# A change to a kernel

A Trainium2 kernel in raw Bass. Each change is traced through the code before it is run; then its result is given, and at the end why.

## The inputs

From the reference program:

~~~python
kernel_name = 'mk_adaln_ffn_d1_seqx_r8_3508ba'
_drawn_inputs = setup_inputs
def setup_inputs(seed: int=0):
    np.random.seed(seed)
    _w = jnp.asarray
    def _rec_inputs():
        import jax
        import jax.numpy as jnp
        _rk = jax.random.key(seed)
        x = -7.109e-05 + 0.9999 * jax.random.normal(jax.random.fold_in(_rk, 1), (32, 32, 256), jnp.float32)
        _lenS = 32 - jax.random.randint(jax.random.fold_in(_rk, 7), (32,), 0, max(1, 32 // 4) + 1, jnp.int32)
        _lenS2 = 32 - jax.random.randint(jax.random.fold_in(_rk, 8), (32,), 0, max(1, 32 // 4) + 1, jnp.int32)
        itok_B_1_198 = jax.random.randint(jax.random.fold_in(_rk, 11), (32,), 1, 199, jnp.int32)
        return (x, itok_B_1_198)
    x, itok_B_1_198 = _rec_inputs()
    def _L0_cond_setup():
        import jax, jax.numpy as jnp
        import numpy as np
        B, C, T = (128, 32, 256)
        S, D = (200, 32)
        key = jax.random.key(seed)
        k1, k2, k3 = jax.random.split(key, 3)
        x = jax.random.normal(k1, (B, C, T), dtype=jnp.float32)
        conditions = jax.random.randint(k2, (B,), 0, S, dtype=jnp.int64)
        weights = jax.random.normal(k3, (S, C, D), dtype=jnp.float32) / jnp.sqrt(jnp.float32(C))
        return {'x': x, 'conditions': conditions, 'weights': weights}
    _L0_cond_all = _L0_cond_setup()
    _L0_cond_in = {k: v for k, v in _L0_cond_all.items() if k in ('weights',)}
    del _L0_cond_all
    def _L0_ffn_setup():
        import jax, jax.numpy as jnp
        import numpy as np
        TOP_K = 4
        key = jax.random.key(seed)
        ks = jax.random.split(key, 8)
        B, S, D, E, H, HS = (2, 256, 256, 16, 128, 512)
        scaled = lambda k, shape, fan: jax.random.normal(k, shape, jnp.float32) * fan ** (-0.5)
        return {'x': jax.random.normal(ks[0], (B, S, D), jnp.float32), 'w_router': scaled(ks[1], (D, E), D), 'we1': scaled(ks[2], (E, D, H), D), 'we3': scaled(ks[3], (E, D, H), D), 'we2': scaled(ks[4], (E, H, D), H), 'ws1': scaled(ks[5], (D, HS), D), 'ws3': scaled(ks[6], (D, HS), D), 'ws2': scaled(ks[7], (HS, D), HS)}
    _L0_ffn_all = _L0_ffn_setup()
    _L0_ffn_in = {k: v for k, v in _L0_ffn_all.items() if k in ('w_router', 'we1', 'we3', 'we2', 'ws1', 'ws3', 'ws2')}
    del _L0_ffn_all
    return {'x': x, 'itok_B_1_198': itok_B_1_198, 'L0_cond_weights': _L0_cond_in['weights'], 'L0_ffn_w_router': _L0_ffn_in['w_router'], 'L0_ffn_we1': _L0_ffn_in['we1'], 'L0_ffn_we3': _L0_ffn_in['we3'], 'L0_ffn_we2': _L0_ffn_in['we2'], 'L0_ffn_ws1': _L0_ffn_in['ws1'], 'L0_ffn_ws3': _L0_ffn_in['ws3'], 'L0_ffn_ws2': _L0_ffn_in['ws2']}
def setup_inputs(seed=0):
    import zlib
    import numpy as np
    out = dict(_drawn_inputs(seed))
    spreads = {}
    factors = {}
    for name, (base, spread) in spreads.items():
        noise = np.random.default_rng([zlib.crc32(name.encode()), seed]).standard_normal(out[name].shape)
        drawn = base * np.exp(spread * noise) if base else spread * noise
        out[name] = jnp.asarray(drawn.astype(out[name].dtype))
    for name, factor in factors.items():
        out[name] = (out[name] * factor).astype(out[name].dtype)
    return out
~~~

## The kernel

This version passes the check below.

~~~python
from contextlib import ExitStack
import numpy as np
import concourse.bass as bass
from concourse import mybir
ALU = mybir.AluOpType
ACT = mybir.ActivationFunctionType
AX = mybir.AxisListType
F32 = mybir.dt.float32
F32R = mybir.dt.float32r
I32 = mybir.dt.int32
U32 = mybir.dt.uint32
P = 128
TOP_K = 4
def adaln_ffn(nc, x, itok, cond_w, w_router, we1, we3, we2, ws1, ws3, ws2, out):
    B, C, D = x.shape
    S = cond_w.shape[0]
    E, _, H = we1.shape
    HS = ws1.shape[1]
    T = B * C
    KD = D // P
    TT = T // P
    Q = P // C
    HALF = T // 2
    TH = HALF // P
    NSH = HS // H
    UNITS = NSH + E
    WC = 2 * KD * H + D
    SLOTS = 4
    assert NSH == SLOTS and E % SLOTS == 0 and H == P and HALF == 512 and TH == 4
    with ExitStack() as ctx:
        def sb(name, shape, dt=F32):
            return ctx.enter_context(nc.sbuf_tensor(name, shape, dt))
        def sem(name):
            return ctx.enter_context(nc.semaphore(name))
        acc = sb("acc", [P, TT, D])
        itok_all = sb("itok_all", [P, B], I32)
        chan = sb("chan", [P, Q])
        chan_i = sb("chan_i", [P, Q], I32)
        gather_idx = sb("gather_idx", [P, TT], I32)
        cond_g = sb("cond_g", [P, TT, C])
        cond_bd = sb("cond_bd", [P, TT, P])
        y_hi = sb("y_hi", [P, KD, T], F32R)
        y_lo = sb("y_lo", [P, KD, T], F32R)
        wr = sb("wr", [P, KD, E])
        wr_hi = sb("wr_hi", [P, KD, E], F32R)
        wr_lo = sb("wr_lo", [P, KD, E], F32R)
        w_raw = sb("w_raw", [P, SLOTS, WC])
        zeros = sb("zeros", [P, WC])
        w_hi = sb("w_hi", [P, SLOTS, WC], F32R)
        w_lo = sb("w_lo", [P, SLOTS, WC], F32R)
        sil = sb("sil", [P, 2, HALF])
        g = sb("g", [P, 2, HALF])
        g_hi = sb("g_hi", [P, 2, HALF], F32R)
        g_lo = sb("g_lo", [P, 2, HALF], F32R)
        lg = sb("lg", [P, TT, E])
        lmax = sb("lmax", [P, TT])
        prob = sb("prob", [P, TT, E])
        psumv = sb("psumv", [P, TT])
        prec = sb("prec", [P, TT])
        top_v = sb("top_v", [P, TT, 8])
        top_i = sb("top_i", [P, TT, 8], U32)
        top_f = sb("top_f", [P, TT, 8])
        top_s = sb("top_s", [P, TT])
        top_r = sb("top_r", [P, TT])
        iota_i = sb("iota_i", [P, E], I32)
        iota_e = sb("iota_e", [P, E])
        pick = sb("pick", [P, TT, E])
        mask = sb("mask", [P, TT, E])
        cw = sb("cw", [P, E, TT])
        gate_ps = [ctx.enter_context(nc.psum_tensor(f"gate_ps{h}", [P, HALF], F32)) for h in range(2)]
        up_ps = [ctx.enter_context(nc.psum_tensor(f"up_ps{h}", [P, HALF], F32)) for h in range(2)]
        down_ps = [[ctx.enter_context(nc.psum_tensor(f"down_ps{h}{j}", [P, 2, D], F32)) for j in range(2)]
                   for h in range(2)]
        y_ps = [[gate_ps[h], up_ps[h]] for h in range(2)]
        lg_ps = down_ps[1][1]
        x_in = [sem(f"x_in{h}") for h in range(2)]
        itok_in = sem("itok_in")
        wr_in = sem("wr_in")
        iota_done = sem("iota_done")
        idx_done = sem("idx_done")
        gathered = [sem(f"gathered{h}") for h in range(2)]
        bd_zero = sem("bd_zero")
        bd_done = sem("bd_done")
        cond_done = sem("cond_done")
        y_hi_done = sem("y_hi_done")
        y_lo_done = sem("y_lo_done")
        wr_hi_done = sem("wr_hi_done")
        wr_lo_done = sem("wr_lo_done")
        lg_done = sem("lg_done")
        route = sem("route")
        exp_in = sem("exp_in")
        exp_done = sem("exp_done")
        w_in = [sem(f"w_in{k}") for k in range(SLOTS)]
        w_hi_done = sem("w_hi_done")
        w_split = sem("w_split")
        gate_done = sem("gate_done")
        up_done = sem("up_done")
        silu_done = sem("silu_done")
        g_done = sem("g_done")
        g_hi_done = sem("g_hi_done")
        g_lo_done = sem("g_lo_done")
        down_done = sem("down_done")
        added = sem("added")
        out_done = sem("out_done")
        x_tiles = x.rearrange("(g q) c t -> (q c) g t", q=Q)
        out_tiles = out.rearrange("(g q) c t -> (q c) g t", q=Q)
        cond_rows = cond_w.rearrange("s c d -> (s c) d")
        def w13(w, slot, m, k):
            at = (m * KD + k) * H
            return w[:, slot, at:at + H]
        def w2(w, slot):
            return w[:, slot, 2 * KD * H:WC]
        def groups(body):
            def run(eng):
                body(eng, 0, None)
                with eng.Fori(0, E // SLOTS) as i:
                    body(eng, (i + 1) * SLOTS, i * SLOTS)
            return run
        block = ctx.enter_context(nc.Block())
        @block.sync
        def _(sp):
            for h in range(2):
                sp.dma_start(acc[:, TH * h:TH * h + TH, :], x_tiles[:, TH * h:TH * h + TH, :]).then_inc(x_in[h], 16)
            def load(eng, unit, expert):
                for k in range(SLOTS):
                    n = unit + k
                    if expert is None:
                        s1, s3 = (w.rearrange("(k p) (s h) -> s p k h", p=P, h=H)[k] for w in (ws1, ws3))
                        s2 = ws2[k * H:(k + 1) * H, :]
                    else:
                        eng.wait_ge(w_split, n - SLOTS + 1)
                        s1, s3 = (w.rearrange("e (k p) h -> e p k h", p=P)[bass.ds(expert + k, 1)]
                                  .rearrange("e p k h -> (e p) k h") for w in (we1, we3))
                        s2 = we2[bass.ds(expert + k, 1)].rearrange("e h d -> (e h) d")
                    for m, s in enumerate((s1, s3)):
                        dst = w_raw[:, k, m * KD * H:(m + 1) * KD * H].rearrange("p (k h) -> p k h", k=KD)
                        eng.dma_start(dst, s).then_inc(w_in[k], 16)
                    eng.dma_start(w2(w_raw, k), s2).then_inc(w_in[k], 16)
            groups(load)(sp)
            for h in range(2):
                for j in range(2):
                    sp.wait_ge(added, 4 * (UNITS - 1) + 2 * h + j + 1)
                    t = TH * h + 2 * j
                    sp.dma_start(out_tiles[:, t:t + 2, :], acc[:, t:t + 2, :]).then_inc(out_done, 16)
            sp.wait_ge(out_done, 16 * 4)
        @block.gpsimd
        def _(pool):
            pool.iota(chan_i[:, :], pattern=[[-C, Q]], base=0, channel_multiplier=1).then_inc(iota_done, 1)
            pool.wait_ge(iota_done, 1)
            pool.iota(iota_i[:, :], pattern=[[1, E]], base=0, channel_multiplier=0).then_inc(iota_done, 1)
            pool.wait_ge(idx_done, Q)
            for t in range(TT):
                pool.indirect_dma_start(
                    cond_g[:, t, :], None, cond_rows,
                    bass.IndirectOffsetOnAxis(ap=gather_idx[:, t:t + 1], axis=0),
                ).then_inc(gathered[t // TH], 16)
            def split(eng, unit, expert):
                for k in range(SLOTS):
                    n = unit + k
                    eng.wait_ge(w_in[k], 48 * ((unit + SLOTS) // SLOTS) if expert is None else (expert + 2 * SLOTS) * (48 // SLOTS))
                    if expert is not None:
                        eng.wait_ge(down_done, 4 * (n - SLOTS + 1))
                    eng.tensor_tensor(w_hi[:, k, :], w_raw[:, k, :], zeros[:, :], ALU.add).then_inc(w_hi_done, 1)
                    eng.wait_ge(w_hi_done, n + 1)
                    eng.tensor_tensor(w_lo[:, k, :], w_raw[:, k, :], w_hi[:, k, :].bitcast(F32), ALU.subtract).then_inc(w_split, 1)
            pool.wait_ge(bd_zero, 2)
            groups(split)(pool)
        @block.scalar
        def _(act):
            act.dma_start(itok_all[:, :], itok.rearrange("(a b) -> a b", a=1).to_broadcast((P, B))).then_inc(itok_in, 16)
            act.dma_start(wr[:, :, :], w_router.rearrange("(k p) e -> p k e", p=P)).then_inc(wr_in, 16)
            act.wait_ge(wr_in, 16)
            act.activation(wr_hi[:, :, :], wr[:, :, :], ACT.Copy).then_inc(wr_hi_done, 1)
            for h in range(2):
                act.wait_ge(cond_done, h + 1)
                for k in range(KD):
                    act.activation(y_hi[:, k, h * HALF:(h + 1) * HALF], y_ps[h][k][:, :], ACT.Copy).then_inc(y_hi_done, 1)
            act.wait_ge(exp_in, 1)
            act.activation(prob[:, :, :], lg[:, :, :], ACT.Exp).then_inc(exp_done, 1)
            def activations(eng, unit, expert):
                for k in range(SLOTS):
                    for h in range(2):
                        s = (unit + k) * 2 + h
                        first = expert is None and k == 0
                        eng.wait_ge(gate_done, s + 1)
                        if not first:
                            eng.wait_ge(g_done, s - 1)
                        eng.activation(sil[:, h, :], gate_ps[h][:, :], ACT.Silu).then_inc(silu_done, 1)
                        eng.wait_ge(g_done, s + 1)
                        if not first:
                            eng.wait_ge(down_done, 2 * (s - 1))
                        eng.activation(g_hi[:, h, :], g[:, h, :], ACT.Copy).then_inc(g_hi_done, 1)
            groups(activations)(act)
        @block.vector
        def _(dve):
            dve.memset(cond_bd[:, :, :], 0.0).then_inc(bd_zero, 1)
            dve.memset(zeros[:, :], 0.0).then_inc(bd_zero, 1)
            dve.wait_ge(iota_done, 2)
            dve.tensor_copy(chan[:, :], chan_i[:, :]).then_inc(route, 1)
            dve.tensor_copy(iota_e[:, :], iota_i[:, :]).then_inc(route, 1)
            dve.wait_ge(route, 2)
            dve.wait_ge(itok_in, 16)
            for q in range(Q):
                r = slice(q * C, (q + 1) * C)
                dve.tensor_scalar(gather_idx[r, :], itok_all[r, q::Q], float(C), chan[r, q:q + 1], ALU.mult, ALU.add).then_inc(idx_done, 1)
            dve.wait_ge(wr_hi_done, 1)
            dve.tensor_tensor(wr_lo[:, :, :], wr[:, :, :], wr_hi[:, :, :].bitcast(F32), ALU.subtract).then_inc(wr_lo_done, 1)
            dve.wait_ge(bd_zero, 1)
            for h in range(2):
                dve.wait_ge(gathered[h], 16 * TH)
                for q in range(Q):
                    r = slice(q * C, (q + 1) * C)
                    t = slice(TH * h, TH * h + TH)
                    dve.tensor_copy(cond_bd[r, t, r], cond_g[r, t, :]).then_inc(bd_done, 1)
            for h in range(2):
                for k in range(KD):
                    dve.wait_ge(y_hi_done, KD * h + k + 1)
                    r = slice(h * HALF, (h + 1) * HALF)
                    dve.tensor_tensor(y_lo[:, k, r], y_ps[h][k][:, :], y_hi[:, k, r].bitcast(F32), ALU.subtract).then_inc(y_lo_done, 1)
            done = [2]
            def chain(ins):
                done[0] += 1
                ins.then_inc(route, 1)
                dve.wait_ge(route, done[0])
            def over_e(v):
                return v.rearrange("p (t a) -> p t a", a=1).to_broadcast((P, TT, E))
            dve.wait_ge(lg_done, 1)
            lg_v = lg_ps[:, 0, 0:TT * E].rearrange("p (t e) -> p t e", e=E)
            chain(dve.tensor_reduce(lmax[:, :], lg_v, AX.X, ALU.max))
            dve.tensor_tensor(lg[:, :, :], lg_v, over_e(lmax[:, :]), ALU.subtract).then_inc(exp_in, 1)
            dve.wait_ge(exp_done, 1)
            chain(dve.tensor_reduce(psumv[:, :], prob[:, :, :], AX.X, ALU.add))
            chain(dve.reciprocal(prec[:, :], psumv[:, :]))
            chain(dve.tensor_tensor(prob[:, :, :], prob[:, :, :], over_e(prec[:, :]), ALU.mult))
            for t in range(TT):
                chain(dve.max(top_v[:, t, :], prob[:, t, :]))
                chain(dve.max_index(top_i[:, t, :], top_v[:, t, :], prob[:, t, :]))
            chain(dve.tensor_copy(top_f[:, :, :], top_i[:, :, :]))
            chain(dve.tensor_reduce(top_s[:, :], top_v[:, :, 0:TOP_K], AX.X, ALU.add))
            chain(dve.reciprocal(top_r[:, :], top_s[:, :]))
            chain(dve.tensor_scalar(top_r[:, :], top_r[:, :], TOP_K / (TOP_K + 1.0), None, ALU.mult))
            iota_v = iota_e[:, :].rearrange("p (a e) -> p a e", a=1).to_broadcast((P, TT, E))
            for k in range(TOP_K):
                to = mask if k == 0 else pick
                chain(dve.tensor_tensor(to[:, :, :], iota_v, over_e(top_f[:, :, k]), ALU.is_equal))
                if k:
                    chain(dve.tensor_tensor(mask[:, :, :], mask[:, :, :], pick[:, :, :], ALU.add))
            chain(dve.tensor_tensor(mask[:, :, :], mask[:, :, :], prob[:, :, :], ALU.mult))
            chain(dve.tensor_tensor(cw[:, :, :].rearrange("p e t -> p t e"), mask[:, :, :], over_e(top_r[:, :]), ALU.mult))
            def add(eng, unit, expert, k, h):
                s = (unit + k) * 2 + h
                for j in range(2):
                    eng.wait_ge(down_done, 2 * s + j + 1)
                    for i in range(2):
                        t = TH * h + 2 * j + i
                        scale = 1.0 / (TOP_K + 1) if expert is None else \
                            cw[:, bass.ds(expert + k, 1), t:t + 1].rearrange("p a b -> p (a b)")
                        ins = eng.scalar_tensor_tensor(out=acc[:, t, :], in0=down_ps[h][j][:, i, :], scalar=scale,
                                                       in1=acc[:, t, :], op0=ALU.mult, op1=ALU.add)
                    ins.then_inc(added, 1)
            def gates(eng, unit, expert):
                for k in range(SLOTS):
                    for h in range(2):
                        s = (unit + k) * 2 + h
                        first = expert is None and k == 0
                        eng.wait_ge(silu_done, s + 1)
                        eng.wait_ge(up_done, s + 1)
                        if not first:
                            eng.wait_ge(g_hi_done, s - 1)
                            eng.wait_ge(g_lo_done, s - 1)
                        eng.tensor_tensor(g[:, h, :], sil[:, h, :], up_ps[h][:, :], ALU.mult).then_inc(g_done, 1)
                        eng.wait_ge(g_hi_done, s + 1)
                        if not first:
                            eng.wait_ge(down_done, 2 * (s - 1))
                        eng.tensor_tensor(g_lo[:, h, :], g[:, h, :], g_hi[:, h, :].bitcast(F32), ALU.subtract).then_inc(g_lo_done, 1)
                        add(eng, unit, expert, k, h)
            groups(gates)(dve)
        @block.tensor
        def _(pe):
            for h in range(2):
                pe.wait_ge(x_in[h], 16)
                pe.wait_ge(bd_done, Q * (h + 1))
                for t in range(TH * h, TH * h + TH):
                    for k in range(KD):
                        c = (t % TH) * P
                        last = pe.matmul(y_ps[h][k][:, c:c + P], acc[:, t, k * P:(k + 1) * P], cond_bd[:, t, :],
                                         start=True, stop=True)
                last.then_inc(cond_done, 1)
            pe.wait_ge(wr_hi_done, 1)
            pe.wait_ge(wr_lo_done, 1)
            pe.wait_ge(y_hi_done, 2 * KD)
            pe.wait_ge(y_lo_done, 2 * KD)
            for t in range(TT):
                for n, (a, b) in enumerate([(y_hi, wr_hi), (y_lo, wr_hi), (y_hi, wr_lo)]):
                    for k in range(KD):
                        last = pe.matmul(lg_ps[:, 0, t * E:(t + 1) * E], a[:, k, t * P:(t + 1) * P], b[:, k, :],
                                         start=(n == 0 and k == 0), stop=(n == 2 and k == KD - 1))
            last.then_inc(lg_done, 1)
            pairs = [(w_hi, y_hi), (w_hi, y_lo), (w_lo, y_hi)]
            def down(eng, unit, k, h, first):
                s = (unit + k) * 2 + h
                eng.wait_ge(g_hi_done, s + 1)
                eng.wait_ge(g_lo_done, s + 1)
                for j in range(2):
                    if not first:
                        eng.wait_ge(added, 2 * (s - 2) + j + 1)
                    for i in range(2):
                        c = (2 * j + i) * P
                        for n, (a, b) in enumerate([(g_hi, w_hi), (g_hi, w_lo), (g_lo, w_hi)]):
                            last = eng.matmul(down_ps[h][j][:, i, :], a[:, h, c:c + P], w2(b, k), start=(n == 0), stop=(n == 2))
                    last.then_inc(down_done, 1)
            def products(eng, unit, expert):
                for k in range(SLOTS):
                    eng.wait_ge(w_split, unit + k + 1)
                    for h in range(2):
                        s = (unit + k) * 2 + h
                        first = expert is None and k == 0
                        for m, (ps, free, ready) in enumerate([(gate_ps, silu_done, gate_done), (up_ps, g_done, up_done)]):
                            if not first:
                                eng.wait_ge(free, s - 1)
                            n = 0
                            for kd in range(KD):
                                for a, b in pairs:
                                    last = eng.matmul(ps[h][:, :], w13(a, k, m, kd), b[:, kd, h * HALF:(h + 1) * HALF],
                                                      start=(n == 0), stop=(n == 3 * KD - 1))
                                    n += 1
                            last.then_inc(ready, 1)
                        down(eng, unit, k, h, first)
            groups(products)(pe)
    return nc
_INS = ["x", "itok_B_1_198", "L0_cond_weights", "L0_ffn_w_router", "L0_ffn_we1", "L0_ffn_we3", "L0_ffn_we2",
        "L0_ffn_ws1", "L0_ffn_ws3", "L0_ffn_ws2"]
def kernel(**inputs):
    import concourse.bacc as bacc
    from concourse.bass_utils import run_bass_kernel_spmd
    nc = bacc.Bacc("TRN2", target_bir_lowering=False, num_devices=1)
    arrays, args = {}, []
    for name in _INS:
        a = np.ascontiguousarray(inputs[name])
        arrays[f"in_{name}"] = a
        args.append(nc.dram_tensor(f"in_{name}", a.shape, mybir.dt.from_np(a.dtype), kind="ExternalInput").ap())
    out = nc.dram_tensor("out", inputs["x"].shape, F32, kind="ExternalOutput").ap()
    adaln_ffn(nc, *args, out)
    return run_bass_kernel_spmd(nc, [arrays], core_ids=[0]).results[0]["out"]
~~~

## The check

Each version is built for the chip and then run in the instruction-level simulator with its race detector on. The run must end, and the outputs must be finite and agree with the reference within bounds. A version can fail by a data race, a semaphore race, a deadlock, NaN or inf, wrong values, a read of memory that it has not written, or a refusal by the build. The simulator fills memory that was never written with NaN and refuses most reads of bytes that still belong to an earlier tile.

## Change 1, to the kernel above

~~~diff
--- before.py
+++ after.py
@@ -26,6 +26,8 @@
     UNITS = NSH + E
     WC = 2 * KD * H + D
     SLOTS = 4
+    EXP_STEP = 3
+    LEAD = 2
     assert NSH == SLOTS and E % SLOTS == 0 and H == P and HALF == 512 and TH == 4
     with ExitStack() as ctx:
         def sb(name, shape, dt=F32):
@@ -66,7 +68,7 @@
         iota_e = sb("iota_e", [P, E])
         pick = sb("pick", [P, TT, E])
         mask = sb("mask", [P, TT, E])
-        cw = sb("cw", [P, E, TT])
+        cw = sb("cw", [P, UNITS, TT])
         gate_ps = [ctx.enter_context(nc.psum_tensor(f"gate_ps{h}", [P, HALF], F32)) for h in range(2)]
         up_ps = [ctx.enter_context(nc.psum_tensor(f"up_ps{h}", [P, HALF], F32)) for h in range(2)]
         down_ps = [[ctx.enter_context(nc.psum_tensor(f"down_ps{h}{j}", [P, 2, D], F32)) for j in range(2)]
@@ -91,6 +93,8 @@
         exp_in = sem("exp_in")
         exp_done = sem("exp_done")
         w_in = [sem(f"w_in{k}") for k in range(SLOTS)]
+        lead_hi = sem("lead_hi")
+        lead_split = sem("lead_split")
         w_hi_done = sem("w_hi_done")
         w_split = sem("w_split")
         gate_done = sem("gate_done")
@@ -155,14 +159,17 @@
                     bass.IndirectOffsetOnAxis(ap=gather_idx[:, t:t + 1], axis=0),
                 ).then_inc(gathered[t // TH], 16)
             def split(eng, unit, expert):
-                for k in range(SLOTS):
+                for k in range(LEAD if expert is None else 0, SLOTS):
                     n = unit + k
                     eng.wait_ge(w_in[k], 48 * ((unit + SLOTS) // SLOTS) if expert is None else (expert + 2 * SLOTS) * (48 // SLOTS))
                     if expert is not None:
                         eng.wait_ge(down_done, 4 * (n - SLOTS + 1))
-                    eng.tensor_tensor(w_hi[:, k, :], w_raw[:, k, :], zeros[:, :], ALU.add).then_inc(w_hi_done, 1)
+                    lead = LEAD if expert is None and k == LEAD else 0
+                    if lead:
+                        eng.wait_ge(lead_split, LEAD)
+                    eng.tensor_tensor(w_hi[:, k, :], w_raw[:, k, :], zeros[:, :], ALU.add).then_inc(w_hi_done, 1 + lead)
                     eng.wait_ge(w_hi_done, n + 1)
-                    eng.tensor_tensor(w_lo[:, k, :], w_raw[:, k, :], w_hi[:, k, :].bitcast(F32), ALU.subtract).then_inc(w_split, 1)
+                    eng.tensor_tensor(w_lo[:, k, :], w_raw[:, k, :], w_hi[:, k, :].bitcast(F32), ALU.subtract).then_inc(w_split, 1 + lead)
             pool.wait_ge(bd_zero, 2)
             groups(split)(pool)
         @block.scalar
@@ -171,17 +178,24 @@
             act.dma_start(wr[:, :, :], w_router.rearrange("(k p) e -> p k e", p=P)).then_inc(wr_in, 16)
             act.wait_ge(wr_in, 16)
             act.activation(wr_hi[:, :, :], wr[:, :, :], ACT.Copy).then_inc(wr_hi_done, 1)
-            for h in range(2):
+            for k in range(LEAD):
+                act.wait_ge(w_in[k], 48)
+                act.activation(w_hi[:, k, :], w_raw[:, k, :], ACT.Copy).then_inc(lead_hi, 1)
+            def round_y(h):
                 act.wait_ge(cond_done, h + 1)
                 for k in range(KD):
                     act.activation(y_hi[:, k, h * HALF:(h + 1) * HALF], y_ps[h][k][:, :], ACT.Copy).then_inc(y_hi_done, 1)
-            act.wait_ge(exp_in, 1)
-            act.activation(prob[:, :, :], lg[:, :, :], ACT.Exp).then_inc(exp_done, 1)
+            round_y(0)
             def activations(eng, unit, expert):
                 for k in range(SLOTS):
                     for h in range(2):
                         s = (unit + k) * 2 + h
                         first = expert is None and k == 0
+                        if expert is None and s == 1:
+                            round_y(1)
+                        if expert is None and s == EXP_STEP:
+                            eng.wait_ge(exp_in, 1)
+                            eng.activation(prob[:, :, :], lg[:, :, :], ACT.Exp).then_inc(exp_done, 1)
                         eng.wait_ge(gate_done, s + 1)
                         if not first:
                             eng.wait_ge(g_done, s - 1)
@@ -193,8 +207,6 @@
             groups(activations)(act)
         @block.vector
         def _(dve):
-            dve.memset(cond_bd[:, :, :], 0.0).then_inc(bd_zero, 1)
-            dve.memset(zeros[:, :], 0.0).then_inc(bd_zero, 1)
             dve.wait_ge(iota_done, 2)
             dve.tensor_copy(chan[:, :], chan_i[:, :]).then_inc(route, 1)
             dve.tensor_copy(iota_e[:, :], iota_i[:, :]).then_inc(route, 1)
@@ -203,20 +215,31 @@
             for q in range(Q):
                 r = slice(q * C, (q + 1) * C)
                 dve.tensor_scalar(gather_idx[r, :], itok_all[r, q::Q], float(C), chan[r, q:q + 1], ALU.mult, ALU.add).then_inc(idx_done, 1)
+            dve.memset(cond_bd[:, :, :], 0.0).then_inc(bd_zero, 1)
+            dve.memset(zeros[:, :], 0.0).then_inc(bd_zero, 1)
+            dve.memset(cw[:, 0:NSH, :], 1.0 / (TOP_K + 1)).then_inc(bd_zero, 1)
             dve.wait_ge(wr_hi_done, 1)
             dve.tensor_tensor(wr_lo[:, :, :], wr[:, :, :], wr_hi[:, :, :].bitcast(F32), ALU.subtract).then_inc(wr_lo_done, 1)
-            dve.wait_ge(bd_zero, 1)
-            for h in range(2):
+            dve.wait_ge(bd_zero, 3)
+            def block_diagonal(h):
                 dve.wait_ge(gathered[h], 16 * TH)
                 for q in range(Q):
                     r = slice(q * C, (q + 1) * C)
                     t = slice(TH * h, TH * h + TH)
                     dve.tensor_copy(cond_bd[r, t, r], cond_g[r, t, :]).then_inc(bd_done, 1)
-            for h in range(2):
+            def rest_of_y(h):
                 for k in range(KD):
                     dve.wait_ge(y_hi_done, KD * h + k + 1)
                     r = slice(h * HALF, (h + 1) * HALF)
                     dve.tensor_tensor(y_lo[:, k, r], y_ps[h][k][:, :], y_hi[:, k, r].bitcast(F32), ALU.subtract).then_inc(y_lo_done, 1)
+            def rest_of_lead(k):
+                dve.wait_ge(lead_hi, k + 1)
+                dve.tensor_tensor(w_lo[:, k, :], w_raw[:, k, :], w_hi[:, k, :].bitcast(F32), ALU.subtract).then_inc(lead_split, 1)
+            rest_of_lead(0)
+            block_diagonal(0)
+            rest_of_y(0)
+            block_diagonal(1)
+            rest_of_lead(1)
             done = [2]
             def chain(ins):
                 done[0] += 1
@@ -224,37 +247,50 @@
                 dve.wait_ge(route, done[0])
             def over_e(v):
                 return v.rearrange("p (t a) -> p t a", a=1).to_broadcast((P, TT, E))
-            dve.wait_ge(lg_done, 1)
             lg_v = lg_ps[:, 0, 0:TT * E].rearrange("p (t e) -> p t e", e=E)
-            chain(dve.tensor_reduce(lmax[:, :], lg_v, AX.X, ALU.max))
-            dve.tensor_tensor(lg[:, :, :], lg_v, over_e(lmax[:, :]), ALU.subtract).then_inc(exp_in, 1)
-            dve.wait_ge(exp_done, 1)
-            chain(dve.tensor_reduce(psumv[:, :], prob[:, :, :], AX.X, ALU.add))
-            chain(dve.reciprocal(prec[:, :], psumv[:, :]))
-            chain(dve.tensor_tensor(prob[:, :, :], prob[:, :, :], over_e(prec[:, :]), ALU.mult))
-            for t in range(TT):
-                chain(dve.max(top_v[:, t, :], prob[:, t, :]))
-                chain(dve.max_index(top_i[:, t, :], top_v[:, t, :], prob[:, t, :]))
-            chain(dve.tensor_copy(top_f[:, :, :], top_i[:, :, :]))
-            chain(dve.tensor_reduce(top_s[:, :], top_v[:, :, 0:TOP_K], AX.X, ALU.add))
-            chain(dve.reciprocal(top_r[:, :], top_s[:, :]))
-            chain(dve.tensor_scalar(top_r[:, :], top_r[:, :], TOP_K / (TOP_K + 1.0), None, ALU.mult))
             iota_v = iota_e[:, :].rearrange("p (a e) -> p a e", a=1).to_broadcast((P, TT, E))
-            for k in range(TOP_K):
-                to = mask if k == 0 else pick
-                chain(dve.tensor_tensor(to[:, :, :], iota_v, over_e(top_f[:, :, k]), ALU.is_equal))
-                if k:
-                    chain(dve.tensor_tensor(mask[:, :, :], mask[:, :, :], pick[:, :, :], ALU.add))
-            chain(dve.tensor_tensor(mask[:, :, :], mask[:, :, :], prob[:, :, :], ALU.mult))
-            chain(dve.tensor_tensor(cw[:, :, :].rearrange("p e t -> p t e"), mask[:, :, :], over_e(top_r[:, :]), ALU.mult))
-            def add(eng, unit, expert, k, h):
-                s = (unit + k) * 2 + h
+            def routing_logits():
+                dve.wait_ge(lg_done, 1)
+                chain(dve.tensor_reduce(lmax[:, :], lg_v, AX.X, ALU.max))
+                dve.tensor_tensor(lg[:, :, :], lg_v, over_e(lmax[:, :]), ALU.subtract).then_inc(exp_in, 1)
+            def routing_softmax():
+                dve.wait_ge(exp_done, 1)
+                chain(dve.tensor_reduce(psumv[:, :], prob[:, :, :], AX.X, ALU.add))
+                chain(dve.reciprocal(prec[:, :], psumv[:, :]))
+                chain(dve.tensor_tensor(prob[:, :, :], prob[:, :, :], over_e(prec[:, :]), ALU.mult))
+            def routing_top(tiles):
+                for t in tiles:
+                    dve.max(top_v[:, t, :], prob[:, t, :]).then_inc(route, 1)
+                done[0] += len(tiles)
+                dve.wait_ge(route, done[0])
+                for t in tiles:
+                    dve.max_index(top_i[:, t, :], top_v[:, t, :], prob[:, t, :]).then_inc(route, 1)
+                done[0] += len(tiles)
+                dve.wait_ge(route, done[0])
+            def routing_masks():
+                chain(dve.tensor_copy(top_f[:, :, :], top_i[:, :, :]))
+                for k in range(TOP_K):
+                    to = mask if k == 0 else pick
+                    chain(dve.tensor_tensor(to[:, :, :], iota_v, over_e(top_f[:, :, k]), ALU.is_equal))
+                    if k:
+                        chain(dve.tensor_tensor(mask[:, :, :], mask[:, :, :], pick[:, :, :], ALU.add))
+            def routing_weights():
+                chain(dve.tensor_reduce(top_s[:, :], top_v[:, :, 0:TOP_K], AX.X, ALU.add))
+                chain(dve.reciprocal(top_r[:, :], top_s[:, :]))
+                chain(dve.tensor_scalar(top_r[:, :], top_r[:, :], TOP_K / (TOP_K + 1.0), None, ALU.mult))
+                chain(dve.tensor_tensor(mask[:, :, :], mask[:, :, :], prob[:, :, :], ALU.mult))
+                chain(dve.tensor_tensor(cw[:, NSH:UNITS, :].rearrange("p e t -> p t e"), mask[:, :, :], over_e(top_r[:, :]), ALU.mult))
+            routing = {1: routing_logits, EXP_STEP: routing_softmax,
+                       EXP_STEP + 1: lambda: routing_top(range(TH)),
+                       EXP_STEP + 2: lambda: routing_top(range(TH, TT)),
+                       EXP_STEP + 3: routing_masks, EXP_STEP + 4: routing_weights}
+            def add(eng, n, h):
+                s = n * 2 + h
                 for j in range(2):
                     eng.wait_ge(down_done, 2 * s + j + 1)
                     for i in range(2):
                         t = TH * h + 2 * j + i
-                        scale = 1.0 / (TOP_K + 1) if expert is None else \
-                            cw[:, bass.ds(expert + k, 1), t:t + 1].rearrange("p a b -> p (a b)")
+                        scale = cw[:, bass.ds(n, 1), t:t + 1].rearrange("p a b -> p (a b)")
                         ins = eng.scalar_tensor_tensor(out=acc[:, t, :], in0=down_ps[h][j][:, i, :], scalar=scale,
                                                        in1=acc[:, t, :], op0=ALU.mult, op1=ALU.add)
                     ins.then_inc(added, 1)
@@ -262,22 +298,30 @@
                 for k in range(SLOTS):
                     for h in range(2):
                         s = (unit + k) * 2 + h
-                        first = expert is None and k == 0
+                        static = expert is None
+                        if static and s == 1:
+                            rest_of_y(1)
                         eng.wait_ge(silu_done, s + 1)
                         eng.wait_ge(up_done, s + 1)
-                        if not first:
+                        if not static or k > 0:
                             eng.wait_ge(g_hi_done, s - 1)
                             eng.wait_ge(g_lo_done, s - 1)
                         eng.tensor_tensor(g[:, h, :], sil[:, h, :], up_ps[h][:, :], ALU.mult).then_inc(g_done, 1)
                         eng.wait_ge(g_hi_done, s + 1)
-                        if not first:
+                        if not static or k > 0:
                             eng.wait_ge(down_done, 2 * (s - 1))
                         eng.tensor_tensor(g_lo[:, h, :], g[:, h, :], g_hi[:, h, :].bitcast(F32), ALU.subtract).then_inc(g_lo_done, 1)
-                        add(eng, unit, expert, k, h)
+                        if h:
+                            add(eng, unit + k, 0)
+                        elif k or not static:
+                            add(eng, unit + k - 1, 1)
+                        if static and s in routing:
+                            routing[s]()
             groups(gates)(dve)
+            add(dve, UNITS - 1, 1)
         @block.tensor
         def _(pe):
-            for h in range(2):
+            def condition(h):
                 pe.wait_ge(x_in[h], 16)
                 pe.wait_ge(bd_done, Q * (h + 1))
                 for t in range(TH * h, TH * h + TH):
@@ -286,47 +330,61 @@
                         last = pe.matmul(y_ps[h][k][:, c:c + P], acc[:, t, k * P:(k + 1) * P], cond_bd[:, t, :],
                                          start=True, stop=True)
                 last.then_inc(cond_done, 1)
-            pe.wait_ge(wr_hi_done, 1)
-            pe.wait_ge(wr_lo_done, 1)
-            pe.wait_ge(y_hi_done, 2 * KD)
-            pe.wait_ge(y_lo_done, 2 * KD)
-            for t in range(TT):
-                for n, (a, b) in enumerate([(y_hi, wr_hi), (y_lo, wr_hi), (y_hi, wr_lo)]):
-                    for k in range(KD):
-                        last = pe.matmul(lg_ps[:, 0, t * E:(t + 1) * E], a[:, k, t * P:(t + 1) * P], b[:, k, :],
-                                         start=(n == 0 and k == 0), stop=(n == 2 and k == KD - 1))
-            last.then_inc(lg_done, 1)
-            pairs = [(w_hi, y_hi), (w_hi, y_lo), (w_lo, y_hi)]
-            def down(eng, unit, k, h, first):
-                s = (unit + k) * 2 + h
+            def logits():
+                pe.wait_ge(wr_hi_done, 1)
+                pe.wait_ge(wr_lo_done, 1)
+                for t in range(TT):
+                    for n, (a, b) in enumerate([(y_hi, wr_hi), (y_lo, wr_hi), (y_hi, wr_lo)]):
+                        for k in range(KD):
+                            last = pe.matmul(lg_ps[:, 0, t * E:(t + 1) * E], a[:, k, t * P:(t + 1) * P], b[:, k, :],
+                                             start=(n == 0 and k == 0), stop=(n == 2 and k == KD - 1))
+                last.then_inc(lg_done, 1)
+            def down(eng, n, k, h, first):
+                s = n * 2 + h
                 eng.wait_ge(g_hi_done, s + 1)
                 eng.wait_ge(g_lo_done, s + 1)
+                if first and h:
+                    eng.wait_ge(exp_in, 1)
                 for j in range(2):
                     if not first:
                         eng.wait_ge(added, 2 * (s - 2) + j + 1)
                     for i in range(2):
                         c = (2 * j + i) * P
-                        for n, (a, b) in enumerate([(g_hi, w_hi), (g_hi, w_lo), (g_lo, w_hi)]):
-                            last = eng.matmul(down_ps[h][j][:, i, :], a[:, h, c:c + P], w2(b, k), start=(n == 0), stop=(n == 2))
+                        for m, (a, b) in enumerate([(g_hi, w_hi), (g_hi, w_lo), (g_lo, w_hi)]):
+                            last = eng.matmul(down_ps[h][j][:, i, :], a[:, h, c:c + P], w2(b, k), start=(m == 0), stop=(m == 2))
                     last.then_inc(down_done, 1)
             def products(eng, unit, expert):
                 for k in range(SLOTS):
-                    eng.wait_ge(w_split, unit + k + 1)
+                    static = expert is None
+                    if static and k < LEAD:
+                        eng.wait_ge(lead_split, k + 1)
+                    else:
+                        eng.wait_ge(w_split, unit + k + 1)
                     for h in range(2):
                         s = (unit + k) * 2 + h
-                        first = expert is None and k == 0
+                        first = static and k == 0
+                        if first:
+                            condition(h)
+                            eng.wait_ge(y_hi_done, KD * (h + 1))
+                            eng.wait_ge(y_lo_done, KD * (h + 1))
+                        if static and s == 1:
+                            logits()
                         for m, (ps, free, ready) in enumerate([(gate_ps, silu_done, gate_done), (up_ps, g_done, up_done)]):
                             if not first:
                                 eng.wait_ge(free, s - 1)
                             n = 0
                             for kd in range(KD):
-                                for a, b in pairs:
+                                for a, b in [(w_hi, y_hi), (w_hi, y_lo), (w_lo, y_hi)]:
                                     last = eng.matmul(ps[h][:, :], w13(a, k, m, kd), b[:, kd, h * HALF:(h + 1) * HALF],
                                                       start=(n == 0), stop=(n == 3 * KD - 1))
                                     n += 1
                             last.then_inc(ready, 1)
-                        down(eng, unit, k, h, first)
+                        if h:
+                            down(eng, unit + k, k, 0, first)
+                        elif k or not static:
+                            down(eng, unit + k - 1, (k - 1) % SLOTS, 1, static and k == 1)
             groups(products)(pe)
+            down(pe, UNITS - 1, SLOTS - 1, 1, False)
     return nc
 _INS = ["x", "itok_B_1_198", "L0_cond_weights", "L0_ffn_w_router", "L0_ffn_we1", "L0_ffn_we3", "L0_ffn_we2",
         "L0_ffn_ws1", "L0_ffn_ws3", "L0_ffn_ws2"]
~~~

### Trace

1. Hunks in order.
   - Constants `EXP_STEP = 3`, `LEAD = 2`.
   - `cw` grows from 16 to 20 units.
   - New semaphores `lead_hi`, `lead_split`.
   - Pool `split` skips static slots 0 and 1, waits on `lead_split`, and increments by 3 once on `w_hi_done` and `w_split`.
   - ACT writes `w_hi` slots 0 and 1. `round_y(1)` and Exp move into `activations`.
   - DVE: memsets move after the index computation, a third one fills `cw[:, 0:NSH, :]`, and `rest_of_lead`, `block_diagonal` and `rest_of_y` are reordered. Routing is spread over s = 1, 3..7, and `add` lags one step and always takes its scalar from `cw`.
   - PE: `condition`, `logits` and the products interleave, and `down` lags one step. Tails after the loops: `add(dve, UNITS - 1, 1)` and `down(pe, UNITS - 1, SLOTS - 1, 1, False)`.

2. Memory. `cw` grows from 512 to 640 bytes per partition. The large buffers sum to roughly 90 KiB, far from the limit. No PSUM tensor is added; the eight banks stay gate 2, up 2, down 4.

3. Do the lead slots count correctly?
   - ACT waits `w_in[0] >= 48`, writes `w_hi[:, 0, :]`, and `lead_hi` becomes 1. Slot 1 makes it 2.
   - DVE `rest_of_lead(k)` waits `lead_hi >= k + 1`, writes `w_lo`, and increments `lead_split`.
   - Pool at k=2 waits `w_in[2] >= 48` and `lead_split >= 2`. Its add takes `w_hi_done` from 0 to 3, the wait is n+1 = 3, and the subtract takes `w_split` to 3. At k=3 both reach 4.
   - In the loop, n=4 gives 5. The totals match the old numbering.

4. Is an increment of 3 on a compute instruction legal? The Trainium skill's overview says compute semaphores increment by 1, against 16 for DMA. Its DMA page speaks of larger increments only for DMAs. The printed code shows no other compute increment above 1, so this stays a small residual risk of refusal. In counting terms, no waiter needs an intermediate value: SP's waits at 1, 2 and 3 are all met by one update, which also implies slots 0, 1 and 2 are finished.

5. Reload of `w_raw[:, 0, :]`. SP waits `w_split >= 1` at n=4. That update follows Pool's `lead_split >= 2`, which follows the DVE subtract, which follows ACT's copy. Both readers of slots 0 and 1 are therefore ordered before the DMA. Slot 2 needs `w_split >= 3`, its own subtract. The `w_in` waits at 48 cannot be met by later loads, since those start only after that chain.

6. Rewrite of `w_hi` slot 0 at n=4. Pool waits `down_done >= 4`, meaning all four increments of unit 0. `down(0, h=1)` is issued after the products of s=2, and the gate/up products of unit 0 are earlier on PE. The Trainium skill says matmuls start and complete in program order, so every reader has finished. At n=19 the wait is 64, unit 15 complete. PE reads slots 0 and 1 after `lead_split`, which carries ACT's write through DVE.

7. Setup order. DVE issues index math, memsets, `wr_lo`, `wait_ge(bd_zero, 3)`, lead 0, diagonal 0, `rest_of_y(0)`, diagonal 1, lead 1. Pool waits `bd_zero >= 2`. Could the wrong memset satisfy it? The three increments come in order from the strict FIFO DVE, and `zeros` is the second. `cond_bd` and the first four `cw` units are covered by 3. ACT finishes both lead copies before `round_y(0)`, needing only loads. PE waits `lead_split >= 1` and then runs `condition(0)`, needing `bd_done >= 4`. No cycle here.

8. PSUM reuse under `condition`. At s=0 `condition(0)` fills gate_ps0 and up_ps0. ACT reads each, and DVE reads each after `y_hi_done`. PE then waits `y_hi_done >= 2` and `y_lo_done >= 2` before the products overwrite. At s=1 the same holds with banks of h=1 and waits at 4. `logits` follows those waits, so all of `y_hi` and `y_lo` is written. `wr_hi_done` and `wr_lo_done` are still waited.

9. `lg_ps` shares down_ps[1][1]. Can `down(0, 1)` overwrite logits still being read? It is called at k=1, h=0 with `static and k == 1`, so `if first and h: eng.wait_ge(exp_in, 1)` applies. `exp_in` comes from the subtract, after the max-reduce passed `chain`. Both reads are over.

10. Early steps by hand for deadlock.
   - s=0: PE products; ACT silu, then waits `g_done >= 1`; DVE g, then g_lo, with no add.
   - s=1: PE `condition(1)`. ACT `round_y(1)` comes after its s=0 work, DVE `rest_of_y(1)` likewise. PE logits, products, then `down(0, 0)` giving `down_done` 2. DVE `add(0, 0)`, then `routing_logits`.
   - s=2: PE waits `silu_done >= 1`, `g_done >= 1`, then `down(0, 1)` on `exp_in`. ACT's g_hi needs `down_done >= 2`, already issued. DVE `add(0, 1)` needs 3 and 4, from `down(0, 1)`.
   - s=3: ACT Exp waits `exp_in`, which DVE gave at s=1; its g_hi needs `down_done >= 4`. PE `down(1, 0)` waits `added >= 1, 2`. DVE softmax waits `exp_done`, issued before silu of s=3.
   All advance.

11. Middle and last trips. At s, ACT and DVE wait `down_done >= 2*(s-1)`, which is down of s-2, issued after products s-1. Those products need `silu_done >= s-2`, `g_done >= s-2` and, at h=0, the `w_split` of their unit. `down` of s-1 waits `added >= 2*(s-3)+j+1`, from DVE stage s-2. No cycle. At dynamic k=0, `down(eng, unit + k - 1, (k - 1) % SLOTS, 1, ...)` uses slot 3, not yet released since Pool needs `down_done` of that unit. At the end s=39 gives `down(19, 0)` in the loop and `down(19, 1)` in the tail. `added` reaches 80; SP waits 77..80, matching the tile order.

12. Read-after-write on `acc`. `add(n, h)` reads tiles written by `add(n-1, h)` on DVE, where the Trainium skill warns that queue order alone is unsafe. `down` for s waits `added` of s-2 for the same j, and DVE waits `down_done` of s, so completion is established. First-unit `acc` comes through `x_in` on PE. `condition(1)` reads tiles 4..7 long before `add(0, 1)`.

13. Routing values. `max` for four tiles, a wait, then `max_index` for four, a wait, twice: each index reads a completed maximum. Softmax at 3, masks at 6, weights at 7, all chained. `cw[:, NSH:UNITS, :]` is complete before unit 4's first add in the loop. Unit 3's `h=1` add uses cw[3] = 0.2, the old constant. Index `n = unit + k` selects expert + 4, correct. `lambda` bodies use fixed ranges. `s in routing` is guarded by `static`.

14. Bank conflicts. DVE adds from down_ps[h][0] while PE writes [h][1], a different bank; a rewrite waits on `added`. ACT silu reads gate_ps[h] while PE writes the up bank or the other half; `free` guards the return. `round_y` and `rest_of_y` touch one bank only in sequence.

15. Operand forms. ACT Copy from F32 SBUF to F32R SBUF matches `wr_hi`, DVE subtract to F32R matches `wr_lo`, and the pointer scalar is [P, 1] F32. All new two-input DVE operands start at partition 0.

16. Weighing. No race, stale read or cycle was found. The riskiest new access is `down(0, 1)` over the logits bank, closed by `eng.wait_ge(exp_in, 1)`. What remains is the increment of 3. The forecast is a pass.

Verdict before the run: it passes the check (chance of passing: 87 in 100).

### Result

The version passed the check.

## Why change 1 passed

A near version deadlocked:

~~~text
DeadlockException: Deadlock detected!
simulate(): machine quiescent with 13 timeline(s) still parked — deadlock:
  Core 0: ACT waits for DVE, DVE waits for ACT.
  The program has branches, so an instruction said to be still to come may never run.
  Core 0: ACT is stuck at I-247 (Activation, kernel.py:206): g_done (Sem130) is 0 and must be >= 1. DVE I-447 (TensorTensor, kernel.py:308) would add 1, but comes 3 instructions after I-442, where DVE is stuck; 15 more instructions would add to it.
  Core 0: DVE is stuck at I-442 (TensorTensor, kernel.py:234): y_hi_done (Sem111) is 2 and must be >= 3. ACT I-249 (Activation, kernel.py:187) would add 1, but comes 1 instruction after I-247, where
~~~

From that version to this one:

~~~diff
--- before.py
+++ after.py
@@ -241,5 +241,4 @@
             block_diagonal(1)
             rest_of_lead(1)
-            rest_of_y(1)
             done = [2]
             def chain(ins):
@@ -301,4 +300,6 @@
                         s = (unit + k) * 2 + h
                         static = expert is None
+                        if static and s == 1:
+                            rest_of_y(1)
                         eng.wait_ge(silu_done, s + 1)
                         eng.wait_ge(up_done, s + 1)
@@ -343,4 +344,6 @@
                 eng.wait_ge(g_hi_done, s + 1)
                 eng.wait_ge(g_lo_done, s + 1)
+                if first and h:
+                    eng.wait_ge(exp_in, 1)
                 for j in range(2):
                     if not first:
~~~

The order between ACT and DVE around the second half of `y` is where the near version broke. In `activations`, ACT issues the silu for s=0, then `eng.wait_ge(g_done, s + 1)`, which needs 1. Only after that does `if expert is None and s == 1:` reach `round_y(1)`, whose copies take `y_hi_done` from 2 to 3 and 4. DVE must therefore issue the s=0 product into `g` before it waits for 3.

The passing version does so. `if static and s == 1:` places `rest_of_y(1)` after stage 0 of `gates`, so `g_done` is already 1 and ACT can move on.

The near version called `rest_of_y(1)` right after `rest_of_lead(1)`, ahead of `groups(gates)(dve)`. Its message names exactly this cycle: ACT at I-247 has `g_done` 0 and needs 1, while DVE at I-442 has `y_hi_done` 2 and needs 3. I-447, which would raise `g_done`, sits behind I-442; I-249, which would raise `y_hi_done`, sits behind I-247. The deciding rule comes from the code and the message: each engine's waits block its own later instructions.

A separate overlap, logits against `down(0, 1)` in one PSUM bank, is held by `eng.wait_ge(exp_in, 1)`.

The trace in hindsight. The forecast was right. Step 10 decided it: it places `round_y(1)` after ACT's s=0 work and `rest_of_y(1)` likewise on DVE, which is the order whose reversal deadlocks. Step 16 ranks the logits bank as riskiest; step 9's line does close that access, but the near version's message shows the ACT and DVE cycle, which only step 10 covers.

Recounted: `cw` 512 to 640 bytes, `w_hi_done` and `w_split` at 3 then 4, the Pool wait of 64 at n=19, and `added` at 77 to 80 all hold.

The result settles step 4's doubt as far as the build and simulator go: the increment of 3 on a Pool instruction was accepted. Its behaviour on a chip was not run.

To carry over. When producer and consumer work is interleaved into staged loops on two in-order engines, list for each engine the waits ahead of each increment that the other needs, and check the first two stages for a cycle.
